# Start-up loads of the attention biases and the expert weights moved from the ScalarE DMA queue to the Sync DMA queue

A Trainium2 kernel in raw Bass, reviewed for correctness before it was run.

## The reference

~~~python
import numpy as np
import jax
import jax.numpy as jnp
def _softmax(x, axis=-1):
    return jax.nn.softmax(x, axis=axis)
def _gelu(x):
    return jax.nn.gelu(x, approximate=True)
def _silu(x):
    return jax.nn.silu(x)
def _sigmoid(x):
    return jax.nn.sigmoid(x)
def _layernorm(x, axis=-1, eps=1e-05):
    m = jnp.mean(x, axis=axis, keepdims=True)
    v = jnp.var(x, axis=axis, keepdims=True)
    return (x - m) / jnp.sqrt(v + eps)
def _scatter_add(tgt, idx, src, axis=0):
    return tgt.at[idx].add(src)
def _segment_sum(src, seg, n):
    return jax.ops.segment_sum(src, seg, n)
kernel_name = 'mk_adaln_d1_jaxref_r8_2581e8'
def setup_inputs(seed: int=0):
    np.random.seed(seed)
    _w = jnp.asarray
    def _L0_attn_setup():
        import jax, jax.numpy as jnp
        import numpy as np
        B, N, C, H = (4, 1024, 128, 16)
        D = C // H
        EPS = 1e-05
        key = jax.random.key(seed)
        ks = jax.random.split(key, 10)
        s = 1.0 / np.sqrt(C)
        return {'x': jax.random.normal(ks[0], (B, N, C), jnp.float32), 'Wq': jax.random.uniform(ks[1], (C, C), jnp.float32, -s, s), 'bq': jax.random.uniform(ks[2], (C,), jnp.float32, -s, s), 'Wk': jax.random.uniform(ks[3], (C, C), jnp.float32, -s, s), 'bk': jax.random.uniform(ks[4], (C,), jnp.float32, -s, s), 'Wv': jax.random.uniform(ks[5], (C, C), jnp.float32, -s, s), 'bv': jax.random.uniform(ks[6], (C,), jnp.float32, -s, s), 'Wo': jax.random.uniform(ks[7], (C, C), jnp.float32, -s, s), 'bo': jax.random.uniform(ks[8], (C,), jnp.float32, -s, s), 'ln_g': jnp.ones((C,), jnp.float32), 'ln_b': jnp.zeros((C,), jnp.float32)}
    _L0_attn_in = _L0_attn_setup()
    def _L0_ffn_setup():
        import jax, jax.numpy as jnp
        import numpy as np
        D, H, E, K = (128, 128, 8, 2)
        def _moe(x, router_w, w_in, b_in, w_out, b_out):
            B, S, Dm = x.shape
            T = B * S
            x2 = x.reshape(T, Dm)
            logits = x2 @ router_w
            probs = jax.nn.softmax(logits, axis=-1)
            top_p, top_e = jax.lax.top_k(probs, K)
            flat_e = top_e.reshape(-1)
            flat_p = top_p.reshape(-1)
            tok = jnp.repeat(jnp.arange(T), K)
            order = jnp.argsort(flat_e)
            se, sp, st = (flat_e[order], flat_p[order], tok[order])
            xd = x2[st]
            N = xd.shape[0]
            h = jnp.zeros((N, H), x.dtype)
            for e in range(E):
                m = (se == e)[:, None]
                h = h + jnp.where(m, jax.nn.gelu(xd @ w_in[e] + b_in[e]), 0.0)
            y = jnp.zeros((N, Dm), x.dtype)
            for e in range(E):
                m = (se == e)[:, None]
                y = y + jnp.where(m, h @ w_out[e] + b_out[e], 0.0)
            y = y * sp[:, None]
            out = jnp.zeros((T, Dm), x.dtype).at[st].add(y)
            return out.reshape(B, S, Dm)
        key = jax.random.key(seed)
        ks = jax.random.split(key, 5)
        s = lambda k, shape, scale: jax.random.normal(k, shape, dtype=jnp.float32) * scale
        return {'input_batch': s(ks[0], (2, 64, D), 1.0), 'router_w': s(ks[1], (D, E), D ** (-0.5)), 'w_in': s(ks[2], (E, D, H), D ** (-0.5)), 'b_in': jnp.zeros((E, H), jnp.float32), 'w_out': s(ks[3], (E, H, D), H ** (-0.5)), 'b_out': jnp.zeros((E, D), jnp.float32)}
    _L0_ffn_in = _L0_ffn_setup()
    _L0_c = _w((lambda *s: np.random.randn(*s).astype(np.float32) * 0.05)(16, 128))
    _L0_wmod = _w((lambda *s: np.random.randn(*s).astype(np.float32) * 0.05)(128, 6 * 128) * 128 ** (-0.5))
    _d = {'L0_attn_x': _L0_attn_in['x'], 'L0_attn_Wq': _L0_attn_in['Wq'], 'L0_attn_bq': _L0_attn_in['bq'], 'L0_attn_Wk': _L0_attn_in['Wk'], 'L0_attn_bk': _L0_attn_in['bk'], 'L0_attn_Wv': _L0_attn_in['Wv'], 'L0_attn_bv': _L0_attn_in['bv'], 'L0_attn_Wo': _L0_attn_in['Wo'], 'L0_attn_bo': _L0_attn_in['bo'], 'L0_attn_ln_g': _L0_attn_in['ln_g'], 'L0_attn_ln_b': _L0_attn_in['ln_b'], 'L0_ffn_router_w': _L0_ffn_in['router_w'], 'L0_ffn_w_in': _L0_ffn_in['w_in'], 'L0_ffn_b_in': _L0_ffn_in['b_in'], 'L0_ffn_w_out': _L0_ffn_in['w_out'], 'L0_ffn_b_out': _L0_ffn_in['b_out'], 'L0_c': _L0_c, 'L0_wmod': _L0_wmod}
    _x0 = _d['L0_attn_x']
    _d['L0_attn_x'] = jax.random.normal(jax.random.fold_in(jax.random.key(seed), 1), (16, 512, 128), dtype=_x0.dtype)
    del _x0
    return _d
def reference(L0_attn_x, L0_attn_Wq, L0_attn_bq, L0_attn_Wk, L0_attn_bk, L0_attn_Wv, L0_attn_bv, L0_attn_Wo, L0_attn_bo, L0_attn_ln_g, L0_attn_ln_b, L0_ffn_router_w, L0_ffn_w_in, L0_ffn_b_in, L0_ffn_w_out, L0_ffn_b_out, L0_c, L0_wmod):
    def _L0_attn_ref(x, Wq, bq, Wk, bk, Wv, bv, Wo, bo, ln_g, ln_b):
        import jax, jax.numpy as jnp
        import numpy as np
        B, N, C, H = (4, 1024, 128, 16)
        D = C // H
        EPS = 1e-05
        b, n, c = x.shape
        q = x @ Wq.T + bq
        k = x @ Wk.T + bk
        v = x @ Wv.T + bv
        split = lambda z: z.reshape(b, n, H, D).transpose(0, 2, 1, 3)
        q, k, v = (split(q), split(k), split(v))
        q = jax.nn.softmax(q, axis=-1)
        k = jax.nn.softmax(k, axis=-2)
        state = jnp.einsum('bhnd,bhne->bhde', k, v)
        out = jnp.einsum('bhnd,bhde->bhne', q, state)
        out = out.transpose(0, 2, 1, 3).reshape(b, n, c)
        mu = out.mean(-1, keepdims=True)
        var = out.var(-1, keepdims=True)
        out = (out - mu) * jax.lax.rsqrt(var + EPS) * ln_g + ln_b
        return out @ Wo.T + bo
    def _L0_ffn_ref(input_batch, router_w, w_in, b_in, w_out, b_out):
        import jax, jax.numpy as jnp
        import numpy as np
        D, H, E, K = (128, 128, 8, 2)
        def _moe(x, router_w, w_in, b_in, w_out, b_out):
            B, S, Dm = x.shape
            T = B * S
            x2 = x.reshape(T, Dm)
            logits = x2 @ router_w
            probs = jax.nn.softmax(logits, axis=-1)
            top_p, top_e = jax.lax.top_k(probs, K)
            flat_e = top_e.reshape(-1)
            flat_p = top_p.reshape(-1)
            tok = jnp.repeat(jnp.arange(T), K)
            order = jnp.argsort(flat_e)
            se, sp, st = (flat_e[order], flat_p[order], tok[order])
            xd = x2[st]
            N = xd.shape[0]
            h = jnp.zeros((N, H), x.dtype)
            for e in range(E):
                m = (se == e)[:, None]
                h = h + jnp.where(m, jax.nn.gelu(xd @ w_in[e] + b_in[e]), 0.0)
            y = jnp.zeros((N, Dm), x.dtype)
            for e in range(E):
                m = (se == e)[:, None]
                y = y + jnp.where(m, h @ w_out[e] + b_out[e], 0.0)
            y = y * sp[:, None]
            out = jnp.zeros((T, Dm), x.dtype).at[st].add(y)
            return out.reshape(B, S, Dm)
        return _moe(input_batch, router_w, w_in, b_in, w_out, b_out)
    x = L0_attn_x
    mod = (_silu(L0_c) @ L0_wmod).reshape(L0_c.shape[0], 6, 1, -1)
    sa, ca, ga, sb, cb, gb = (mod[:, 0], mod[:, 1], mod[:, 2], mod[:, 3], mod[:, 4], mod[:, 5])
    ga = (2 * (ga >= 0) - 1) * jnp.maximum(jnp.abs(ga), 0.25)
    gb = (2 * (gb >= 0) - 1) * jnp.maximum(jnp.abs(gb), 0.25)
    h = _layernorm(x, axis=-1) * (1 + ca) + sa
    x = x + ga * _L0_attn_ref(h, L0_attn_Wq, L0_attn_bq, L0_attn_Wk, L0_attn_bk, L0_attn_Wv, L0_attn_bv, L0_attn_Wo, L0_attn_bo, L0_attn_ln_g, L0_attn_ln_b)
    h = _layernorm(x, axis=-1) * (1 + cb) + sb
    x = x + gb * _L0_ffn_ref(h, L0_ffn_router_w, L0_ffn_w_in, L0_ffn_b_in, L0_ffn_w_out, L0_ffn_b_out)
    return x
_drawn_inputs = setup_inputs
def setup_inputs(seed=0):
    import zlib
    import numpy as np
    out = dict(_drawn_inputs(seed))
    spreads = {'L0_attn_ln_g': (1.0, 0.2),
     'L0_attn_ln_b': (0.0, 0.466),
     'L0_ffn_b_in': (0.0, 0.8),
     'L0_ffn_b_out': (0.0, 0.723)}
    factors = {'L0_attn_Wq': 3.272, 'L0_attn_bq': 32.857, 'L0_attn_bk': 64.0, 'L0_attn_bo': 4.05}
    for name, (base, spread) in spreads.items():
        noise = np.random.default_rng([zlib.crc32(name.encode()), seed]).standard_normal(out[name].shape)
        drawn = base * np.exp(spread * noise) if base else spread * noise
        out[name] = jnp.asarray(drawn.astype(out[name].dtype))
    for name, factor in factors.items():
        out[name] = (out[name] * factor).astype(out[name].dtype)
    return out
~~~

## The kernel before

This version passed the check below.

Parts that the change does not touch are left out, as marked.

~~~python
from contextlib import ExitStack
import concourse.bass as bass
from concourse import mybir
F32 = mybir.dt.float32
F32R = mybir.dt.float32r
ALU = mybir.AluOpType
ACT = mybir.ActivationFunctionType
AX = mybir.AxisListType
P = 128
LN_EPS = 1e-5
GATE_MIN = 0.25
HEAD_DIM = 8
DMA = 16
def adaln_block(nc, x, Wq, bq, Wk, bk, Wv, bv, Wo, bo, ln_g, ln_b, router_w, w_in, b_in, w_out, b_out, c, wmod, out, gate_scratch, route_scratch):
    NB, NTOK, C = x.shape
    T = NTOK // P
    NE = router_w.shape[1]
    HEADS = C // HEAD_DIM
    NMOD = wmod.shape[1] // C
    ROW = 32
    U = 4
    ON_POOL = (1, 3)
    PARTS = 4
    assert C == P and NTOK == 512 and NE == 8 and w_in.shape[2] == P and NMOD == 6
    x_v = x.rearrange("b (p t) c -> b p (t c)", t=T)
    out_v = out.rearrange("b (p t) c -> b p (t c)", t=T)
    with ExitStack() as ctx:
        def sb(name, shape, dt=F32):
            return ctx.enter_context(nc.sbuf_tensor(name, shape, dt))
        def sem(name):
            return ctx.enter_context(nc.semaphore(name))
# ... lines 32 to 42 left out
        NROW = NE + 3
        rows = sb("rows", [NROW, P])
        cols = sb("cols", [P, NROW])
        bo_bc = sb("bo_bc", [NB, P])
        bv_mask = sb("bv_mask", [P, P])
        bq_ld = sb("bq_ld", [33, P])
        bq_tmp = sb("bq_tmp", [33, P], F32R)
        bq_pad = sb("bq_pad", [P, P], F32R)
        bq_ones = sb("bq_ones", [P, P], F32R)
        bq_ones32 = sb("bq_ones32", [P, P])
        rw = sb("rw", [P, NE])
        win = sb("win", [P, NE, P])
        win_hi = sb("win_hi", [P, NE, P], F32R)
        win_lo = sb("win_lo", [P, NE, P], F32R)
        wout = sb("wout", [P, NE, P])
        bout_ld = sb("bout_ld", [2 * NE, P])
        bout_hi = sb("bout_hi", [P, P], F32R)
        bout_lo = sb("bout_lo", [P, P], F32R)
        c_sb = sb("c_sb", [NB, P])
        silu_c = sb("silu_c", [NB, P])
        silu_cT = sb("silu_cT", [P, NB])
        wmod_sb = sb("wmod_sb", [P, NMOD, P])
        modT = sb("modT", [P, NB, 5])
        gsign_b = sb("gsign_b", [P, NB])
        gabs_b = sb("gabs_b", [P, NB])
        gsign_a = sb("gsign_a", [NB, P])
        gabs_a = sb("gabs_a", [NB, P])
        ga_rows = sb("ga_rows", [NB, 2, P])
        lnb_bc = sb("lnb_bc", [P, NB])
        attn_const = sb("attn_const", [NB, P])
        gates = sb("gates", [P, NB, 2, P])
        x_all = sb("x_all", [P, NB, T, P])
        st1 = sb("st1", [P, T, 6])
        mv1 = sb("mv1", [P, T, 2])
        ve1 = sb("ve1", [P, T])
        rstd1 = sb("rstd1", [P, T])
        xn1 = sb("xn1", [P, T, P])
        modA = sb("modA", [P, 2])
        h = sb("h", [P, NTOK])
        h_hi = sb("h_hi", [P, NTOK], F32R)
        h_lo = sb("h_lo", [P, NTOK], F32R)
        kmax = sb("kmax", [P, 1])
        kbmax = sb("kbmax", [P, 1])
        kshift = sb("kshift", [P, 1])
        ekT = sb("ekT", [P, NTOK])
        ksum = sb("ksum", [P, 1])
        kinv = sb("kinv", [P, 1])
        ek = sb("ek", [P, T, P])
        qmax = sb("qmax", [P, T * HEADS])
        qs = sb("qs", [P, T * HEADS, HEAD_DIM])
        eq = sb("eq", [P, T * HEADS, HEAD_DIM])
        qsum = sb("qsum", [P, T * HEADS])
        qinv = sb("qinv", [P, T * HEADS])
        qn = sb("qn", [P, T * HEADS, HEAD_DIM])
        qT = sb("qT", [P, NTOK])
        v_sb = sb("v_sb", [P, T, P])
        s1 = sb("s1", [P, P])
        s2 = sb("s2", [P, P])
        srow = sb("srow", [P, 1])
        smean = sb("smean", [P, 1])
        s3 = sb("s3", [P, P])
        outT = sb("outT", [P, NTOK])
        sq = sb("sq", [P, NTOK])
        wog = sb("wog", [P, P])
        ve_o = sb("ve_o", [P, T])
        rstd_o = sb("rstd_o", [P, T])
        st2 = sb("st2", [P, T, 6])
        mv2 = sb("mv2", [P, T, 2])
        ve2 = sb("ve2", [P, T])
        rstd2 = sb("rstd2", [P, T])
        xn2 = sb("xn2", [P, T, P])
        modB = sb("modB", [P, 2, 2])
        modG = sb("modG", [P, 2, 1])
        h2 = sb("h2", [P, NTOK])
        h2_hi = sb("h2_hi", [P, 2, NTOK], F32R)
        h2_lo = sb("h2_lo", [P, 2, NTOK], F32R)
        lg = sb("lg", [P, T, NE])
        top = sb("top", [P, T, 8])
        top2 = sb("top2", [P, T, 8])
        lg_cut = sb("lg_cut", [P, T, NE])
        lshift = sb("lshift", [P, T, NE])
        elg = sb("elg", [P, T, NE])
        esum = sb("esum", [P, T])
        einv = sb("einv", [P, T])
        chosen = sb("chosen", [P, T, NE])
        echosen = sb("echosen", [P, T, NE])
        gate_hi = sb("gate_hi", [P, T, NE], F32R)
        gate2 = sb("gate2", [P, T, P])
        gateT = sb("gateT", [P, 2, NTOK], F32R)
        gate_rows = sb("gate_rows", [ROW + NE, NTOK])
        gate_bc = sb("gate_bc", [P, 2, NE, NTOK])
        u = sb("u", [P, U, NTOK])
        v = sb("v", [P, U, NTOK])
        yg = sb("yg", [P, NTOK])
        pH = ctx.enter_context(nc.psum_tensor("pH", [P, 2, NTOK], F32))
        pC = ctx.enter_context(nc.psum_tensor("pC", [P, NTOK], F32))
        pY = ctx.enter_context(nc.psum_tensor("pY", [P, NTOK], F32))
        pB = ctx.enter_context(nc.psum_tensor("pB", [P, NTOK], F32))
        pQV = ctx.enter_context(nc.psum_tensor("pQV", [P, T, 2, P], F32))
        pA = ctx.enter_context(nc.psum_tensor("pA", [P, NTOK], F32))
        pQV_flat = pQV[:, :, :, :].rearrange("p t w c -> p (t w c)")
        pQT = pQV_flat[:, 0:NTOK]
        pS = pC[:, 0:P]
        pSSQ = pB[:, T * NE:T * NE + T]
        q_view = pQV[:, :, 0, :].rearrange("p t (h d) -> p t h d", d=HEAD_DIM)
        s = {n: sem(n) for n in (
            "x_loaded c_loaded w_loaded rows_loaded bias_loaded experts_loaded const_set const_ready bq_set silu_ready tr_silu tr_w tr_rows siluT_ready cols_ready "
            "w_hi_ready attn_w_ready wo_gain_ready bv_ready mm_mod mm_ga prep_mod gate_steps ga_ready gates_stored gates_loaded "
            "win_hi_ready bout_hi_ready expert_w_ready "
            "st1_done mv1_done ve1_done rstd1_ready xn1_ready "
            "hT_done modA_ready h_ready hhi_ready hlo_ready kT_done kmax_done kbmax_done kshift_ready ek_exp kinv_ready qv_done qmax_done qs_ready v_ready "
            "eq_ready qsum_done qinv_ready qn_ready ekT_done ek_ready qT_done qT_ready state_done s1_done s2_done smean_done s_ready out_done "
            "outT_ready sq_ready ssq_done veo_done rstdo_ready xg_ready wog_ready wo_done x1_ready st2_done mv2_done ve2_done rstd2_ready xn2_ready "
            "modB_ready h2T_done h2_ready h2hi_ready h2lo_ready logits_done lg_ready top_done top2_done cut_done lshift_ready elg_ready "
            "esum_done einv_done chosen_done echosen_done gate_done ghi_done gate2_ready gateT_done gateT_ready "
            "gf_ready row_stored modG_ready mm1_done gelu_done v_done vp_done mm2_done yg_ready yT_done out_ready stored"
        ).split() + [f"part{j}_{half}" for j in range(PARTS) for half in range(2)]}
        def w(eng, name, value):
            if not (isinstance(value, int) and value <= 0):
                eng.wait_ge(s[name], value)
        def weighed(b, e):
            if e < 0:
                b, e = b - 1, e + NE
            mine = [i for i in range(NE) if (i in ON_POOL) == (e in ON_POOL)]
            return "vp_done" if e in ON_POOL else "v_done", len(mine) * b + mine.index(e) + 1
        N_FULL = NB - 4
        def run(eng, step, after={}):
            for b in (-4, -3, -2, -1, 0):
                step(b, b % 2)
                if b in after:
                    after[b]()
            with eng.Fori(1, N_FULL - 2, 2) as i:
                step(i, 1)
                step(i + 1, 0)
            for b in range(N_FULL - 1, NB + 1):
                step(b, b % 2)
        def has(b, stage):
            return not isinstance(b, int) or 0 <= b + stage < NB
        block = ctx.enter_context(nc.Block())
        @block.sync
        def _(sp):
            sp.dma_start(x_all[:, 0, :, :], x_v[0]).then_inc(s["x_loaded"], DMA)
            for j, wt in enumerate((Wq, Wv, Wk, Wo)):
                sp.dma_start(w_nat[:, j, :], wt).then_inc(s["w_loaded"], DMA)
            def spread_mod_gates():
                sp.wait_ge(s["ga_ready"], 3)
                sp.dma_start(gate_scratch, ga_rows[:, :, :].rearrange("b w c -> b (w c)")).then_inc(s["gates_stored"], DMA)
                sp.wait_ge(s["gates_stored"], DMA)
                sp.dma_start(gates[:, :, :, :].rearrange("p b w c -> p (b w c)"),
                             gate_scratch.rearrange("(a b) n -> a (b n)", a=1).to_broadcast([P, NB * 2 * P])).then_inc(s["gates_loaded"], DMA)
            def step(b, par):
                nxt = (par + 1) % 2
                if has(b, 5):
                    sp.wait_ge(s["x_loaded"], DMA * (b + 5))
                    sp.dma_start(x_all[:, b + 5, :, :], x_v[b + 5]).then_inc(s["x_loaded"], DMA)
                if isinstance(b, int) and b == -3:
                    spread_mod_gates()
                if has(b, -1):
                    sp.wait_ge(s["out_ready"], b)
                    sp.dma_start(out_v[b - 1], x_all[:, b - 1, :, :]).then_inc(s["stored"], DMA)
                if has(b, 1):
                    sp.wait_ge(s["gf_ready"], b + 2)
                    sp.dma_start(route_scratch[nxt], gate_rows[ROW:ROW + NE, :]).then_inc(s["row_stored"], DMA)
                    sp.wait_ge(s["row_stored"], DMA * (b + 2))
                    for j in range(PARTS):
                        es = slice(j * NE // PARTS, (j + 1) * NE // PARTS)
                        sp.dma_start(gate_bc[:, nxt, es, :].rearrange("p e n -> p (e n)"),
                                     route_scratch[nxt, es, :].rearrange("(a e) n -> a (e n)", a=1).to_broadcast([P, NE // PARTS * NTOK])
                                     ).then_inc(s[f"part{j}_{nxt}"], DMA)
            run(sp, step)
            sp.wait_ge(s["stored"], DMA * NB)
        @block.gpsimd
        def _(pool):
            pool.memset(neg_half[:, :], -0.5)
            pool.memset(ones_col[:, :], 1.0)
            pool.memset(ident[:, :], 0.0).then_inc(s["const_set"], 1)
            pool.wait_ge(s["const_set"], 1)
            pool.affine_select(out=ident[:, :], in_=ident[:, :], compare_op=ALU.not_equal, fill=1.0, base=0,
                               pattern=[[-1, P]], channel_multiplier=1).then_inc(s["const_ready"], 1)
            def masks():
                pool.memset(blockmask[:, :], 1.0).then_inc(s["const_set"], 1)
                pool.wait_ge(s["const_set"], 2)
                bm = blockmask[:, :].rearrange("p (h d) -> p h d", d=HEAD_DIM)
                pool.affine_select(out=bm, in_=bm, compare_op=ALU.is_ge, fill=0.0, base=0,
                                   pattern=[[-HEAD_DIM, HEADS], [0, HEAD_DIM]], channel_multiplier=1).then_inc(s["const_set"], 1)
                pool.wait_ge(s["const_set"], 3)
                pool.affine_select(out=bm, in_=bm, compare_op=ALU.is_ge, fill=0.0, base=HEAD_DIM - 1,
                                   pattern=[[HEAD_DIM, HEADS], [0, HEAD_DIM]], channel_multiplier=-1).then_inc(s["const_ready"], 1)
                pool.memset(gate2[:, :, :], 0.0)
                pool.memset(top2[:, :, :], 3.0e38).then_inc(s["const_ready"], 1)
            def rstd_L(n):
                pool.wait_ge(s["ve1_done"], n + 1)
                pool.tensor_tensor(rstd1[:, :], ve1[:, :], neg_half[:, :], ALU.pow).then_inc(s["rstd1_ready"], 1)
            def mod_A(n):
                pool.tensor_copy(modA[:, :], modT[:, n, 0:2]).then_inc(s["modA_ready"], 1)
            def mod_B(n, par):
                w(pool, "h2hi_ready", n - 1)
                pool.tensor_copy(modB[:, par, :], modT[:, n, 2:4]).then_inc(s["modB_ready"], 1)
            def mod_G(b, par):
                w(pool, "yg_ready", b - 1)
                pool.tensor_copy(modG[:, par, :], modT[:, b, 4:5]).then_inc(s["modG_ready"], 1)
            def gated_const(n):
                pool.tensor_tensor(x_all[:, n, :, :], x_all[:, n, :, :],
                                   gates[:, n, 1, :].unsqueeze(1).to_broadcast([P, T, P]), ALU.add).then_inc(s["xg_ready"], 1)
                pool.tensor_tensor(wog[:, :], wo_gain[:, :], gates[:, n, 0, :], ALU.mult).then_inc(s["wog_ready"], 1)
            def rstd_O(n):
                pool.wait_ge(s["veo_done"], n + 1)
                pool.tensor_tensor(rstd_o[:, :], ve_o[:, :], neg_half[:, :], ALU.pow).then_inc(s["rstdo_ready"], 1)
            def h2_low(n, par):
                pool.wait_ge(s["h2hi_ready"], n + 1)
                pool.tensor_tensor(h2_lo[:, par, :], h2[:, :], h2_hi[:, par, :].bitcast(F32), ALU.subtract).then_inc(s["h2lo_ready"], 1)
            def weigh(b, par, e):
                pool.wait_ge(s["gelu_done"], NE * b + e + 1)
                pool.wait_ge(s[f"part{e * PARTS // NE}_{par}"], DMA // 2 * (b + 2 - par))
                w(pool, "mm2_done", NE * b + e - U + 1)
                pool.tensor_tensor(v[:, e % U, :], u[:, e % U, :], gate_bc[:, par, e, :], ALU.mult).then_inc(s["vp_done"], 1)
            def rstd_B(n):
                pool.wait_ge(s["ve2_done"], n + 1)
                pool.tensor_tensor(rstd2[:, :], ve2[:, :], neg_half[:, :], ALU.pow).then_inc(s["rstd2_ready"], 1)
            def step(b, par):
                Y, M, B, A2, A1, L = (has(b, k) for k in range(-1, 5))
                nxt = (par + 1) % 2
                if isinstance(b, int) and b == -3:
                    pool.wait_ge(s["prep_mod"], 4)
                if isinstance(b, int) and b == -2:
                    pool.wait_ge(s["gates_loaded"], DMA)
                    pool.wait_ge(s["wo_gain_ready"], 1)
                if isinstance(b, int) and b == 0:
                    pool.wait_ge(s["prep_mod"], 5)
                if B:
                    mod_B(b + 1, nxt)
                if M:
                    mod_G(b, par)
                if A1:
                    mod_A(b + 3)
                if L:
                    rstd_L(b + 4)
                if A2:
                    gated_const(b + 2)
                if M:
                    weigh(b, par, 1)
                if B:
                    h2_low(b + 1, nxt)
                if M:
                    weigh(b, par, 3)
                if A2:
                    rstd_O(b + 2)
                    rstd_B(b + 2)
            run(pool, step, after={-4: masks})
        @block.scalar
        def _(act):
            act.dma_start(c_sb[:, :], c).then_inc(s["c_loaded"], DMA)
            act.dma_start(wmod_sb[:, :, :], wmod.rearrange("k (j c) -> k j c", j=NMOD)).then_inc(s["c_loaded"], DMA)
            act.dma_start(rows[0:NE, :], b_in).then_inc(s["rows_loaded"], DMA)
            for j, r in enumerate((bk, ln_g, ln_b)):
                act.dma_start(rows[NE + j:NE + j + 1, :], r.rearrange("(a n) -> a n", a=1)).then_inc(s["rows_loaded"], DMA)
            for row in (0, 32):
                act.dma_start(bq_ld[row:row + 1, :], bq.rearrange("(a n) -> a n", a=1)).then_inc(s["bias_loaded"], DMA)
            act.dma_start(bo_bc[:, :], bo.rearrange("(a n) -> a n", a=1).to_broadcast([NB, P])).then_inc(s["bias_loaded"], DMA)
            act.dma_start(bv_mask[:, :], bv.rearrange("(a n) -> a n", a=1).to_broadcast([P, P])).then_inc(s["bias_loaded"], DMA)
            act.dma_start(rw[:, :], router_w).then_inc(s["experts_loaded"], DMA)
            act.dma_start(win[:, :, :], w_in.rearrange("e d h -> d e h")).then_inc(s["experts_loaded"], DMA)
            act.dma_start(wout[:, :, :], w_out.rearrange("e h d -> h e d")).then_inc(s["experts_loaded"], DMA)
            for row in (0, NE):
                act.dma_start(bout_ld[row:row + NE, :], b_out).then_inc(s["experts_loaded"], DMA)
            act.wait_ge(s["c_loaded"], DMA * 2)
            act.activation(silu_c[:, :], c_sb[:, :], ACT.Silu).then_inc(s["silu_ready"], 1)
            act.wait_ge(s["tr_w"], 4)
            act.activation(wqv_hi[:, :, :].rearrange("p a c -> p (a c)"), pQT[:, 0:2 * P], ACT.Copy).then_inc(s["w_hi_ready"], 1)
            act.activation(wk_hi[:, :], pQT[:, 2 * P:3 * P], ACT.Copy).then_inc(s["w_hi_ready"], 1)
            act.activation(woT[:, :], pQT[:, 3 * P:4 * P], ACT.Copy).then_inc(s["w_hi_ready"], 1)
            def expert_parts():
                act.wait_ge(s["experts_loaded"], DMA * 5)
                act.activation(win_hi[:, :, :], win[:, :, :], ACT.Copy).then_inc(s["win_hi_ready"], 1)
            def h_evac(n):
                act.wait_ge(s["hT_done"], n + 1)
                act.wait_ge(s["modA_ready"], n + 1)
                act.activation(h[:, :], pA[:, :], ACT.Identity, bias=modA[:, 1:2], scale=modA[:, 0:1]).then_inc(s["h_ready"], 1)
                act.activation(h_hi[:, :], pA[:, :], ACT.Identity, bias=modA[:, 1:2], scale=modA[:, 0:1]).then_inc(s["hhi_ready"], 1)
            def h2_evac(n, par):
                act.wait_ge(s["h2T_done"], n + 1)
                act.wait_ge(s["modB_ready"], n + 1)
                w(act, "h2lo_ready", n)
                act.activation(h2[:, :], pB[:, :], ACT.Identity, bias=modB[:, par, 1:2], scale=modB[:, par, 0:1]).then_inc(s["h2_ready"], 1)
                act.activation(h2_hi[:, par, :], pB[:, :], ACT.Identity, bias=modB[:, par, 1:2], scale=modB[:, par, 0:1]).then_inc(s["h2hi_ready"], 1)
            def exp_k(n):
                act.wait_ge(s["kshift_ready"], n + 1)
                act.activation(ekT[:, :], pA[:, :], ACT.Exp, bias=kshift[:, 0:1], accum_out=ksum[:, :]).then_inc(s["ek_exp"], 1)
            def exp_q(n):
                act.wait_ge(s["qs_ready"], n + 1)
                act.activation(eq[:, :, :], qs[:, :, :], ACT.Exp).then_inc(s["eq_ready"], 1)
            def exp_router(n):
                act.wait_ge(s["lshift_ready"], n + 1)
                act.activation(elg[:, :, :], lshift[:, :, :], ACT.Exp).then_inc(s["elg_ready"], 1)
            def ek_evac(n):
                act.wait_ge(s["ekT_done"], n + 1)
                act.activation(ek[:, :, :].rearrange("p t c -> p (t c)"), pA[:, :], ACT.Copy).then_inc(s["ek_ready"], 1)
            def qT_evac(n):
                act.wait_ge(s["qT_done"], n + 1)
                act.activation(qT[:, :], pQT, ACT.Copy).then_inc(s["qT_ready"], 1)
            def v_evac(n):
                act.wait_ge(s["qs_ready"], n + 1)
                act.activation(v_sb[:, :, :], pQV[:, :, 1, :], ACT.Copy).then_inc(s["v_ready"], 1)
            def outT_evac(n):
                act.wait_ge(s["out_done"], n + 1)
                act.activation(sq[:, :], pC[:, :], ACT.Square).then_inc(s["sq_ready"], 1)
                act.activation(outT[:, :], pC[:, :], ACT.Copy).then_inc(s["outT_ready"], 1)
            def gateT_evac(n, par):
                act.wait_ge(s["gateT_done"], n + 1)
                w(act, "row_stored", DMA * n)
                act.activation(gate_rows[ROW:ROW + NE, :], pB[ROW:ROW + NE, :], ACT.Copy).then_inc(s["gf_ready"], 1)
                act.activation(gateT[:, par, :], pB[:, :], ACT.Copy).then_inc(s["gateT_ready"], 1)
            def gelu(b, e):
                act.wait_ge(s["mm1_done"], NE * b + e + 1)
                w(act, *weighed(b, e - U))
                act.activation(u[:, e % U, :], pH[:, e % 2, :], ACT.Gelu_apprx_tanh, bias=cols[:, e:e + 1]).then_inc(s["gelu_done"], 1)
            def y_gate(b, par):
                act.wait_ge(s["mm2_done"], NE * (b + 1))
                act.wait_ge(s["modG_ready"], b + 1)
                act.activation(yg[:, :], pY[:, :], ACT.Copy, scale=modG[:, par, 0:1]).then_inc(s["yg_ready"], 1)
            def step(b, par):
                Y, M, B, A2, A1, L = (has(b, k) for k in range(-1, 5))
                nxt = (par + 1) % 2
                if M:
                    gelu(b, 0)
                if A1:
                    h_evac(b + 3)
                if B:
                    h2_evac(b + 1, nxt)
                if M:
                    gelu(b, 1)
                if Y:
                    y_gate(b - 1, nxt)
                if M:
                    gelu(b, 2)
                if A2:
                    outT_evac(b + 2)
                if M:
                    gelu(b, 3)
                if B:
                    exp_router(b + 1)
                if A1:
                    exp_k(b + 3)
                    exp_q(b + 3)
                    v_evac(b + 3)
                if M:
                    gelu(b, 4)
                    gelu(b, 5)
                if B:
                    gateT_evac(b + 1, nxt)
                if A1:
                    ek_evac(b + 3)
                if M:
                    gelu(b, 6)
                    gelu(b, 7)
                if A1:
                    qT_evac(b + 3)
            run(act, step, after={-3: expert_parts})
        @block.tensor
        def _(pe):
            mm = pe.matmul
            pe.wait_ge(s["const_ready"], 1)
            pe.wait_ge(s["silu_ready"], 1)
            pe.transpose(pH[:, 0, 0:NB], silu_c[:, :], ident[0:NB, 0:NB]).then_inc(s["tr_silu"], 1)
            pe.wait_ge(s["w_loaded"], DMA * 4)
            for j in range(4):
                pe.transpose(pQT[:, j * P:(j + 1) * P], w_nat[:, j, :], ident[:, :]).then_inc(s["tr_w"], 1)
            pe.wait_ge(s["rows_loaded"], DMA * 4)
            pe.transpose(pC[:, 0:NROW], rows[:, :], ident[0:NROW, 0:NROW]).then_inc(s["tr_rows"], 1)
            pe.wait_ge(s["siluT_ready"], 1)
            for i, j in enumerate((1, 0, 4, 3, 5)):
                m = mm(pB[:, i * NB:(i + 1) * NB], wmod_sb[:, j, :], silu_cT[:, :], start=True, stop=True)
            m.then_inc(s["mm_mod"], 1)
            mm(pY[0:NB, 0:P], silu_cT[:, :], wmod_sb[:, 2, :], start=True, stop=True)
            pe.wait_ge(s["cols_ready"], 2)
            pe.wait_ge(s["w_hi_ready"], 3)
            mm(pY[0:NB, P:2 * P], lnb_bc[:, :], woT[:, :], start=True, stop=True).then_inc(s["mm_ga"], 1)
            pe.wait_ge(s["attn_w_ready"], 5)
            def experts_here():
                pe.wait_ge(s["experts_loaded"], DMA * 5)
                pe.wait_ge(s["expert_w_ready"], 2)
            def hT(n):
                pe.wait_ge(s["xn1_ready"], T * (n + 1))
                w(pe, "ek_ready", n)
                for t in range(T):
                    i = pe.transpose(pA[:, t * P:(t + 1) * P], xn1[:, t, :], ident[:, :])
                i.then_inc(s["hT_done"], 1)
            def kT(n):
                pe.wait_ge(s["hlo_ready"], n + 1)
                mm(pA[:, :], wk_hi[:, :], h_hi[:, :], start=True, stop=False)
                mm(pA[:, :], wk_lo[:, :], h_hi[:, :], start=False, stop=False)
                mm(pA[:, :], wk_hi[:, :], h_lo[:, :], start=False, stop=True).then_inc(s["kT_done"], 1)
            def qv(n):
                w(pe, "qT_ready", n)
                hi = wqv_hi[:, :, :].rearrange("p a c -> p (a c)")
                lo = wqv_lo[:, :, :].rearrange("p a c -> p (a c)")
                for t in range(T):
                    o = pQV[:, t, :, :].rearrange("p a c -> p (a c)")
                    ts = slice(t * P, (t + 1) * P)
                    mm(o, h_hi[:, ts], hi, start=True, stop=False)
                    mm(o, h_hi[:, ts], lo, start=False, stop=False)
                    mm(pQV[:, t, 0, :], bq_ones[:, :], bq_pad[:, :], start=False, stop=False)
                    i = mm(o, h_lo[:, ts], hi, start=False, stop=True)
                i.then_inc(s["qv_done"], 1)
            def ek_back(n):
# ... lines 448 to 488 left out
            def logits(n):
                pe.wait_ge(s["h2hi_ready"], n + 1)
                for t in range(T):
                    i = mm(pB[:, t * NE:(t + 1) * NE], h2[:, t * P:(t + 1) * P], rw[:, :], start=True, stop=True)
                i.then_inc(s["logits_done"], 1)
            def gate_turn(n):
# ... lines 495 to 508 left out
            def combine(b, par, e):
# ... lines 510 to 514 left out
                w(pe, *weighed(b, e))
                mm(pY[:, :], wout[:, e, :], v[:, e % U, :], start=False, stop=(e == NE - 1)).then_inc(s["mm2_done"], 1)
            def y_turn(b):
                clip = (lambda n: n) if not isinstance(b, int) else (lambda n: min(n, NB))
# ... lines 519 to 524 left out
                i.then_inc(s["yT_done"], 1)
            def step(b, par):
                Y, M, B, A2, A1, L = (has(b, k) for k in range(-1, 5))
                nxt = (par + 1) % 2
# ... lines 529 to 579 left out
                if M:
                    combine(b, par, 5)
            run(pe, step, after={-2: experts_here})
        @block.vector
        def _(dve):
# ... lines 585 to 607 left out
            def attention_parts():
# ... lines 609 to 612 left out
                dve.wait_ge(s["cols_ready"], 1)
                dve.tensor_copy(lnb_bc[:, :], cols[:, NE + 2:NE + 3].to_broadcast([P, NB])).then_inc(s["cols_ready"], 1)
                dve.wait_ge(s["mm_mod"], 1)
                for i, plus in enumerate((1.0, 0.0, 1.0, 0.0)):
# ... lines 617 to 620 left out
                dve.tensor_tensor(wk_lo[:, :], pQT[:, 2 * P:3 * P], wk_hi[:, :].bitcast(F32), ALU.subtract).then_inc(s["attn_w_ready"], 1)
                dve.wait_ge(s["bias_loaded"], DMA * 4)
                dve.tensor_copy(bq_tmp[32:33, :], bq_ld[32:33, :]).then_inc(s["bq_set"], 1)
                dve.tensor_copy(bq_pad[0:1, :], bq_ld[0:1, :]).then_inc(s["attn_w_ready"], 1)
                dve.wait_ge(s["bq_set"], 3)
                dve.tensor_tensor(bq_pad[32:33, :], bq_ld[32:33, :], bq_tmp[32:33, :].bitcast(F32), ALU.subtract).then_inc(s["attn_w_ready"], 1)
                dve.tensor_scalar(wo_gain[:, :], woT[:, :], cols[:, NE + 1:NE + 2], None, ALU.mult).then_inc(s["wo_gain_ready"], 1)
                dve.wait_ge(s["mm_ga"], 1)
                hold_gate(gsign_a[:, :], gabs_a[:, :], pY[0:NB, 0:P], ga_rows[:, 0, :], "ga_ready")
                dve.tensor_tensor(attn_const[:, :], pY[0:NB, P:2 * P], bo_bc[:, :], ALU.add).then_inc(s["ga_ready"], 1)
                dve.wait_ge(s["ga_ready"], 2)
                dve.tensor_tensor(ga_rows[:, 1, :], ga_rows[:, 0, :], attn_const[:, :], ALU.mult).then_inc(s["ga_ready"], 1)
            def state_parts():
                dve.wait_ge(s["const_ready"], 3)
                dve.tensor_tensor(bv_mask[:, :], bv_mask[:, :], blockmask[:, :], ALU.mult).then_inc(s["bv_ready"], 1)
                hold_gate(gsign_b[:, :], gabs_b[:, :], pmod[:, 4, :], modT[:, :, 4], "prep_mod")
                dve.wait_ge(s["bv_ready"], 1)
            def expert_parts():
                dve.wait_ge(s["experts_loaded"], DMA * 5)
                dve.tensor_copy(bout_hi[0:2 * NE, :], bout_ld[:, :]).then_inc(s["bout_hi_ready"], 1)
                dve.wait_ge(s["win_hi_ready"], 1)
                dve.tensor_tensor(win_lo[:, :, :], win[:, :, :], win_hi[:, :, :].bitcast(F32), ALU.subtract).then_inc(s["expert_w_ready"], 1)
                dve.wait_ge(s["bout_hi_ready"], 1)
                dve.tensor_tensor(bout_lo[0:2 * NE, :], bout_ld[:, :], bout_hi[0:2 * NE, :].bitcast(F32), ALU.subtract).then_inc(s["expert_w_ready"], 1)
            def x_here(n):
                dve.wait_ge(s["x_loaded"], DMA * (n + 1))
# ... lines 647 to 672 left out
            def q_shift(n):
# ... lines 674 to 676 left out
                dve.tensor_tensor(qs[:, :, :].rearrange("p (t h) d -> p t h d", t=T), q_view,
                                  qmax[:, :].rearrange("p (t h) -> p t h", t=T).unsqueeze(3).to_broadcast([P, T, HEADS, HEAD_DIM]),
                                  ALU.subtract).then_inc(s["qs_ready"], 1)
            def q_sum(n):
# ... lines 681 to 684 left out
            def q_norm(n):
                dve.wait_ge(s["qinv_ready"], n + 1)
                dve.tensor_tensor(qn[:, :, :], eq[:, :, :], qinv[:, :].unsqueeze(2).to_broadcast([P, T * HEADS, HEAD_DIM]),
                                   ALU.mult).then_inc(s["qn_ready"], 1)
            def k_inv(n):
                dve.wait_ge(s["ek_exp"], n + 1)
                dve.reciprocal(kinv[:, :], ksum[:, :]).then_inc(s["kinv_ready"], 1)
            def state_out(n):
# ... lines 693 to 696 left out
                dve.wait_ge(s["s1_done"], n + 1)
                dve.scalar_tensor_tensor(out=s2[:, :], in0=s1[:, :], scalar=1.0, in1=bv_mask[:, :], op0=ALU.mult, op1=ALU.add,
                                         accum_out=srow[:, :]).then_inc(s["s2_done"], 1)
                dve.wait_ge(s["s2_done"], n + 1)
# ... lines 701 to 731 left out
            def route(n):
# ... lines 733 to 739 left out
                dve.wait_ge(s["top2_done"], n + 1)
                dve.tensor_tensor(lshift[:, :, :], lg[:, :, :], top[:, :, 0:1].to_broadcast([P, T, NE]),
                                  ALU.subtract).then_inc(s["lshift_ready"], 1)
                for t in range(T):
                    dve.match_replace(lg_cut[:, t, :], top2[:, t, :], lg[:, t, :], -3.0e38).then_inc(s["cut_done"], 1)
            def gates_out(n):
# ... lines 746 to 755 left out
                gate = gate2[:, :, ROW:ROW + NE]
                dve.tensor_tensor(gate, echosen[:, :, :], einv[:, :].unsqueeze(2).to_broadcast([P, T, NE]),
                                  ALU.mult).then_inc(s["gate_done"], 1)
                dve.wait_ge(s["gate_done"], n + 1)
# ... lines 760 to 769 left out
            def residual2(b):
                dve.wait_ge(s["yT_done"], b + 1)
                xb = x_all[:, b, :, :]
                dve.tensor_tensor(xb, pB[:, :].rearrange("p (t c) -> p t c", t=T), xb, ALU.add).then_inc(s["out_ready"], 1)
            def step(b, par):
                Y, M, B, A2, A1, L = (has(b, k) for k in range(-1, 5))
                nxt = (par + 1) % 2
# ... lines 777 to 825 left out
                if A2:
                    ln2_apply(b + 2)
            run(dve, step, after={-4: attention_parts, -3: state_parts, -2: expert_parts})
_INS = ["L0_attn_x", "L0_attn_Wq", "L0_attn_bq", "L0_attn_Wk", "L0_attn_bk", "L0_attn_Wv", "L0_attn_bv", "L0_attn_Wo",
        "L0_attn_bo", "L0_attn_ln_g", "L0_attn_ln_b", "L0_ffn_router_w", "L0_ffn_w_in", "L0_ffn_b_in", "L0_ffn_w_out",
        "L0_ffn_b_out", "L0_c", "L0_wmod"]
def kernel(**inputs):
# ... lines 833 to 837 left out
    for name in _INS:
        a = np.ascontiguousarray(inputs[name])
        arrays[f"in_{name}"] = a
        args.append(nc.dram_tensor(f"in_{name}", a.shape, mybir.dt.from_np(a.dtype), kind="ExternalInput").ap())
    x_shape = arrays["in_L0_attn_x"].shape
    out = nc.dram_tensor("out", x_shape, F32, kind="ExternalOutput").ap()
    gate_scratch = nc.dram_tensor("gate_scratch", (x_shape[0], 2 * P), F32, kind="Internal").ap()
    route_scratch = nc.dram_tensor("route_scratch", (2, arrays["in_L0_ffn_router_w"].shape[1], 4 * P), F32, kind="Internal").ap()
# ... lines 846 to 849 left out
~~~

## The change

The change shortens the prologue on ScalarE, which should reach the SiLU of the conditioning rows and the evacuation of the transposed weights sooner. Nine load instructions leave its stream. The four bias loads go to the Sync engine directly after the attention weights. The five expert loads follow in a helper that runs after step -4, behind the second batch of x. Buffers, semaphores and wait values stay as they were.

~~~diff
--- before.py
+++ after.py
@@ -183,8 +183,18 @@
         def _(sp):
             sp.dma_start(x_all[:, 0, :, :], x_v[0]).then_inc(s["x_loaded"], DMA)
             for j, wt in enumerate((Wq, Wv, Wk, Wo)):
                 sp.dma_start(w_nat[:, j, :], wt).then_inc(s["w_loaded"], DMA)
+            for row in (0, 32):
+                sp.dma_start(bq_ld[row:row + 1, :], bq.rearrange("(a n) -> a n", a=1)).then_inc(s["bias_loaded"], DMA)
+            sp.dma_start(bo_bc[:, :], bo.rearrange("(a n) -> a n", a=1).to_broadcast([NB, P])).then_inc(s["bias_loaded"], DMA)
+            sp.dma_start(bv_mask[:, :], bv.rearrange("(a n) -> a n", a=1).to_broadcast([P, P])).then_inc(s["bias_loaded"], DMA)
+            def load_experts():
+                sp.dma_start(rw[:, :], router_w).then_inc(s["experts_loaded"], DMA)
+                sp.dma_start(win[:, :, :], w_in.rearrange("e d h -> d e h")).then_inc(s["experts_loaded"], DMA)
+                sp.dma_start(wout[:, :, :], w_out.rearrange("e h d -> h e d")).then_inc(s["experts_loaded"], DMA)
+                for row in (0, NE):
+                    sp.dma_start(bout_ld[row:row + NE, :], b_out).then_inc(s["experts_loaded"], DMA)
             def spread_mod_gates():
                 sp.wait_ge(s["ga_ready"], 3)
                 sp.dma_start(gate_scratch, ga_rows[:, :, :].rearrange("b w c -> b (w c)")).then_inc(s["gates_stored"], DMA)
                 sp.wait_ge(s["gates_stored"], DMA)
@@ -208,9 +218,9 @@
                         es = slice(j * NE // PARTS, (j + 1) * NE // PARTS)
                         sp.dma_start(gate_bc[:, nxt, es, :].rearrange("p e n -> p (e n)"),
                                      route_scratch[nxt, es, :].rearrange("(a e) n -> a (e n)", a=1).to_broadcast([P, NE // PARTS * NTOK])
                                      ).then_inc(s[f"part{j}_{nxt}"], DMA)
-            run(sp, step)
+            run(sp, step, after={-4: load_experts})
             sp.wait_ge(s["stored"], DMA * NB)
         @block.gpsimd
         def _(pool):
             pool.memset(neg_half[:, :], -0.5)
@@ -295,17 +305,8 @@
             act.dma_start(wmod_sb[:, :, :], wmod.rearrange("k (j c) -> k j c", j=NMOD)).then_inc(s["c_loaded"], DMA)
             act.dma_start(rows[0:NE, :], b_in).then_inc(s["rows_loaded"], DMA)
             for j, r in enumerate((bk, ln_g, ln_b)):
                 act.dma_start(rows[NE + j:NE + j + 1, :], r.rearrange("(a n) -> a n", a=1)).then_inc(s["rows_loaded"], DMA)
-            for row in (0, 32):
-                act.dma_start(bq_ld[row:row + 1, :], bq.rearrange("(a n) -> a n", a=1)).then_inc(s["bias_loaded"], DMA)
-            act.dma_start(bo_bc[:, :], bo.rearrange("(a n) -> a n", a=1).to_broadcast([NB, P])).then_inc(s["bias_loaded"], DMA)
-            act.dma_start(bv_mask[:, :], bv.rearrange("(a n) -> a n", a=1).to_broadcast([P, P])).then_inc(s["bias_loaded"], DMA)
-            act.dma_start(rw[:, :], router_w).then_inc(s["experts_loaded"], DMA)
-            act.dma_start(win[:, :, :], w_in.rearrange("e d h -> d e h")).then_inc(s["experts_loaded"], DMA)
-            act.dma_start(wout[:, :, :], w_out.rearrange("e h d -> h e d")).then_inc(s["experts_loaded"], DMA)
-            for row in (0, NE):
-                act.dma_start(bout_ld[row:row + NE, :], b_out).then_inc(s["experts_loaded"], DMA)
             act.wait_ge(s["c_loaded"], DMA * 2)
             act.activation(silu_c[:, :], c_sb[:, :], ACT.Silu).then_inc(s["silu_ready"], 1)
             act.wait_ge(s["tr_w"], 4)
             act.activation(wqv_hi[:, :, :].rearrange("p a c -> p (a c)"), pQT[:, 0:2 * P], ACT.Copy).then_inc(s["w_hi_ready"], 1)
~~~

## The check

The check is the build for the chip, then a run in the instruction-level simulator with its race detector on. The run must end, and the outputs must be finite and agree with the reference within bounds. The ways it can end:

A. it passes
B. a data race: two accesses to the same memory (SBUF, PSUM or DRAM) that nothing orders, a PSUM bank conflict among them
C. a semaphore race: a wait that different increments can meet, or an increment or clear that is not ordered with a wait and can change what the wait sees
D. deadlock or hang: instructions wait on each other for ever, whether the build finds the cycle, the simulator stops, or the run times out
E. NaN or inf turns up in an output or on the way
F. wrong values: finite, but they differ from the reference by more than the check allows
G. a read of memory that was never written or still holds another tile's data, or an access out of bounds
H. the build refuses the kernel: no space, an operand or instruction that the hardware rules do not allow, or a check of the builder such as low-precision accumulation
I. the chip stops the program with an error

## The review, before the run

The diff moves the issue point of nine DMAs and touches no compute instruction. The risks are a consumer that relied on the old issue point, a semaphore total that no longer fits its waits, and a cycle through Sync, which now has blocking waits around these loads.

**Bias counts.** `bias_loaded` gets two `bq_ld` rows, `bo_bc` and `bv_mask`: 4 × 16 = 64. The visible wait is `dve.wait_ge(s["bias_loaded"], DMA * 4)`, the full total, so completion order among the four does not matter. No increment of this semaphore remains on ScalarE, so nothing is counted twice.

**Expert counts.** `rw`, `win`, `wout` and two `bout_ld` halves give 5 × 16 = 80. ScalarE, VectorE and TensorE each wait for `DMA * 5`, again the full total. `load_experts` is called once, because `run` invokes `after[b]` only in the unrolled head.

**Bias consumers.** `bq_ld` and `bo_bc` are read in `attention_parts` after the wait. `bv_mask` is multiplied in place in `state_parts`, hooked after step -3, later in the same VectorE stream than the wait hooked after -4. PE sees the query bias only through `attn_w_ready`, where it waits for 5.

**Expert consumers.**
- `win` is read by ScalarE in its `expert_parts` (after -3) and by VectorE (after -2). Both wait first.
- `rw` is read in `logits`. Its first batch is b+1 = 0, at step -1, and `experts_here` runs after -2.
- `wout` is read in `combine`, from b = 0 on, behind the same wait.
- `bout_ld` is read only after the VectorE wait.

**Deadlock.** This place deserves the least trust, because Sync now issues the expert loads between blocking steps.
- The bias loads precede every wait on Sync.
- At step(-4), `has(b, 5)` is true and Sync waits for `x_loaded` ≥ 16, which its own first DMA meets. The parts for `b - 1` and `b + 1` are off, since -5 and -3 are out of range. `load_experts` therefore issues without help from another engine.
- Only at step(-3) does Sync block on others, in `sp.wait_ge(s["ga_ready"], 3)`. That needs VectorE's `attention_parts`, which needs `bias_loaded`, `mm_mod` and `mm_ga`. PE's prologue up to `mm_ga` needs `const_ready`, `w_loaded`, `rows_loaded`, `silu_ready` and `w_hi_ready`, plus VectorE's copies. None of that chain waits for `experts_loaded`, and the expert DMAs are already issued by then.
- Had the hook been -3, the loads would sit behind `ga_ready`. Even that chain contains no expert wait.

**Later Sync waits.** The `gf_ready` wait starts at b = -1, for batch 0. It follows the expert loads in program order, so it cannot hold them back.

**Races on destinations.** Each moved destination is written once by DMA and lies in its own tensor. `bq_ld` rows 0 and 32 are disjoint, as are `bout_ld` rows 0–7 and 8–15. The old issue point had no wait ahead of it, so a competing writer in the omitted lines that was not itself ordered behind the load by its semaphore would already have been unordered. The new points are no weaker.

**Queue legality.** Sync and ScalarE both issue hardware-generated DMAs on the same 16 engines, by the Trainium skill's page "DMA: Bandwidth & Descriptors". None of the moved copies casts: these inputs and their tiles are all F32. `win` gives 128 × 8 = 1024 runs of 512 bytes, far below the per-engine limit. Sync already issues broadcast loads of the same form in `spread_mod_gates`.

**x loads.** `x_loaded` is still serial: every next DMA waits for `DMA * (b + 5)`. The expert loads use another semaphore and cannot fill that count.

**Names.** `load_experts` closes over function arguments and tiles that all exist. The signature `run(eng, step, after={})` accepts the hook.

**ScalarE.** It loses only issue instructions. Every activation keeps its own wait, so an earlier start exposes nothing. Numerics are unchanged.

The remaining doubt is a wait on these semaphores in the omitted VectorE prologue. No unblocked increment has been put behind anything that prologue could hold up.

Chances: A 95%, B 1%, C 1%, D 1%, E 0.3%, F 0.5%, G 0.5%, H 0.5%, I 0.2%.

Forecast: A.

## The result

The version passed the check.

## Which parts matter

Each of these was run through the same check:

- the change without its part at lines 212 to 212 (from `run(sp, step)`) of the kernel before: deadlocked ("DeadlockException: Deadlock detected! / simulate(): machine quiescent with 30 timeline(s) still parked — deadlock: /   core 0 I-1158: parked on DeviceAcquire { device: Engine { engine: PE, component: WAIT_STAGE }, role: OTHER, parts: DeviceParts { mask: 65535, mode: 0 } }")
- the change without its part at lines 299 to 307 (from `for row in (0, 32):`) of the kernel before: failed with a data race ("RaceCondition: Single-core race (core 0) / WRITE(bq_ld) without proper synchronization with prior op WRITE(bq_ld) that updates bias_loaded to 16, but this WRITE only waited on bias_loaded >= 0. Both are SDMA packets (numbered per (queue, engine) ring, over the whole run, in the order their producers registered them): prior is packets on HWDGE queue of SP (qSPDynamicHW) engines 0 (#5 on engine 0); current is packets on HWDGE queue of Activation (qActDynamicHW) engines 0 (#6 on engine 0): different DMA queues, and nothing but a waited semaphore orders pack")

## Why

The version passes because the change moves only where nine DMAs are issued. Each moved load is still issued exactly once, and Sync meets no wait ahead of it that depends on its data.

**One set of loads.** `bias_loaded` receives two `bq_ld` rows, `bo_bc` and `bv_mask`, which is 4 × 16 = 64. The visible reader waits for all of it: `dve.wait_ge(s["bias_loaded"], DMA * 4)`. `experts_loaded` receives 5 × 16 = 80, and ScalarE, VectorE and TensorE each wait for `DMA * 5`. With full totals, the order in which the loads of one group complete does not matter.

A run shows what a leftover copy does. With the old ScalarE lines kept, the check failed with a data race: "WRITE(bq_ld) without proper synchronization with prior op WRITE(bq_ld)". The message places one write on `qSPDynamicHW` and the other on `qActDynamicHW`, and says that this write "only waited on bias_loaded >= 0". By arithmetic, both semaphores would also have received twice their intended total, so a wait for 64 could have been met by a mixture of copies. The run stopped on the double write, so that second effect was not shown separately.

**The helper must be called.** `load_experts` is only a definition until `run(sp, step, after={-4: load_experts})` calls it. `run` applies `after` only in its unrolled head, so it is called once.

With the old `run(sp, step)` kept in its place, the check deadlocked. ScalarE's wait in `expert_parts` comes after its step -3, VectorE's and TensorE's waits come after their step -2, and no instruction in the code shown raises `experts_loaded`. This is a missing increment rather than a cycle. The message names PE in `WAIT_STAGE` among "30 timeline(s) still parked". It prints only that one and does not say which wait it stands at.

**The hook's place.** In step(-4) Sync waits only for `x_loaded` ≥ 16, which its own first DMA meets. The expert loads then issue. The first wait on another engine is `sp.wait_ge(s["ga_ready"], 3)` in step(-3), later in Sync's stream.

A hook after -1 would close a cycle (not run). In Sync's stream the wait `sp.wait_ge(s["gf_ready"], b + 2)` of step(-1) would precede the loads. In ScalarE's stream the `experts_loaded` wait after -3 precedes `gateT_evac(0)`, which raises `gf_ready` in step(-1). Sync would wait for ScalarE and ScalarE for Sync.

**The biases must come before the `ga_ready` wait.** VectorE waits for `bias_loaded` in `attention_parts`, before it raises `ga_ready` to 3. Sync issues the bias loads ahead of every wait, so the order holds. Had they been issued after `spread_mod_gates`, Sync would have waited for `ga_ready` ahead of them while VectorE waited for them ahead of raising it (not run).

**Destinations.** Rows 0 and 32 of `bq_ld` and rows 0–7 and 8–15 of `bout_ld` are disjoint. `bv_mask` is rewritten in place by VectorE in `state_parts`, later in the same stream than its bias wait.

**Not settled.** No timing is shown, so whether the prologue became shorter is open. Hooks at -3 and -2 look safe by reading but were not run. Part of the VectorE and TensorE code is left out above; for it the passing run stands in place of a reading.

## On a chip

No chip run or timing is shown. The Trainium skill's page "DMA: Bandwidth & Descriptors" says that DMAs from both queues share the same 16 engines and that completion is not FIFO; the visible waits on the full totals, in the code, do not depend on that order. The same page says that issuing from another engine saves only sequencer issue time, so the gain remains to be measured.

## The review in hindsight

The forecast of A was right. The deciding step was to walk Sync's stream in order: "The parts for `b - 1` and `b + 1` are off, since -5 and -3 are out of range. `load_experts` therefore issues without help from another engine." That puts the expert loads ahead of the first wait on another engine.

The two runs with a part left out bear on two other steps of the review. "No increment of this semaphore remains on ScalarE, so nothing is counted twice" matters: with the old lines kept, the check failed with a data race on `bq_ld`. "`load_experts` is called once" matters too: without the call, the check deadlocked.

One point was thinner than it could have been. The review tried the hook at -3, a harmless neighbour by reading, and did not look for the latest safe place. Reading `gf_ready` in step(-1) against ScalarE's `expert_parts` after -3 gives that limit.

## What to carry to other kernels

When DMAs move from one engine's stream to another's, check that the old issue lines are gone and that the new helper is really called. Here the leftover copy gave a data race on the destination, and the missing call gave a deadlock.
Recount each semaphore's increments against its waits, and prefer waits for the full total, since the Trainium skill's page "DMA: Bandwidth & Descriptors" says that DMA completion is not FIFO.
